# A change to a kernel

A Trainium2 kernel in raw Bass. Each change is traced through the code before it is run; then its result is given, and at the end why.

## The inputs

The reference program's inputs, by name, type and shape:

~~~text
L0_attn_a_x: float32 [32, 256, 128]
L0_attn_a_Wq: float32 [128, 128]
L0_attn_a_Wk: float32 [128, 128]
L0_attn_a_Wq2: float32 [128, 128]
L0_attn_a_Wk2: float32 [128, 128]
L0_attn_a_Wv: float32 [128, 128]
L0_attn_a_Wproj: float32 [128, 128]
L0_attn_b_W_charge: float32 [1, 128]
L0_attn_b_b_charge: float32 [1]
L0_attn_b_W_shell: float32 [64, 128]
L0_attn_b_b_shell: float32 [64]
L0_attn_b_omega: float32 [32, 64]
L0_attn_b_rff_bias: float32 [32]
L0_attn_b_W_combine: float32 [64, 320]
L0_attn_b_W_v: float32 [128, 128]
L0_attn_b_b_v: float32 [128]
L0_attn_b_W_out: float32 [128, 128]
L0_attn_b_b_out: float32 [128]
L0_attn_b_log_temp: float32 []
L0_ffn_centroids: float32 [8, 128]
L0_ffn_ln_g: float32 [128]
L0_ffn_ln_b: float32 [128]
L0_ffn_w1: float32 [8, 128, 512]
L0_ffn_b1: float32 [8, 512]
L0_ffn_w2: float32 [8, 512, 128]
L0_ffn_b2: float32 [8, 128]
~~~

## The kernel

This version passes the check below. Parts that the changes do not touch are left out, as marked.

~~~python
import math
from contextlib import ExitStack
import concourse.bass as bass
from concourse import mybir
F32 = mybir.dt.float32
BF16 = mybir.dt.bfloat16
I32 = mybir.dt.int32
U32 = mybir.dt.uint32
ALU = mybir.AluOpType
ACT = mybir.ActivationFunctionType
AX = mybir.AxisListType
P = 128
D = 128
B, T = 32, 256
TOKENS = B * T
TILES = TOKENS // P
PER = T // P
H = 16
DH = D // H
E = 8
# ... lines 21 to 23 left out
SLOTS = CAP // P
SHELL, RFF, ORDER = 64, 32, 4
# ... lines 26 to 28 left out
GROUP = 4
PASSES = 8
CANDS = 15
# ... lines 32 to 35 left out
ROOM = 1
def wait_apart(eng, semaphore, value, passed):
    eng.wait_ge(semaphore, value)
    eng.sem_inc(passed, 1)
class Chain:
    def __init__(self, eng, sem):
        self.eng, self.sem, self.n = eng, sem, 0
    def __call__(self, ins):
        self.n += 1
        ins.then_inc(self.sem, 1)
        self.eng.wait_ge(self.sem, self.n)
def phase(nc, body, *args):
    used = []
    def sem(name):
        used.append(nc.alloc_semaphore(name))
        return used[-1]
# ... lines 52 to 54 left out
def build(nc, d):
    with ExitStack() as whole:
        def keep(name, shape, dt=F32):
            return whole.enter_context(nc.sbuf_tensor(name, shape, dt))
        k = {
            "x": keep("x", [P, TILES, D]),
            "ident": keep("ident", [P, P]),
# ... lines 62 to 64 left out
            "scores": keep("scores", [P, E, TILES]),
        }
        norm_rows = nc.dram_tensor("norm_rows", (TOKENS, D), F32, kind="Internal").ap()
        ffn_rows = nc.dram_tensor("ffn_rows", (TOKENS, D), F32, kind="Internal").ap()
# ... lines 69 to 79 left out
def load_x(nc, sem, d, k):
# ... lines 81 to 85 left out
    with nc.Block() as block:
        @block.sync
        def _(sp):
            for q in range(loads):
                part = slice(q * TILES // loads, (q + 1) * TILES // loads)
                sp.dma_start(k["x"][:, part, :], x_dram[:, part, :]).then_inc(loaded[q], 16)
            sp.dma_start(k["ident"][:], d["c_ident"]).then_inc(ident_loaded, 16)
# ... lines 93 to 99 left out
def statistics(nc, sem, k, tag, twice=False):
    with ExitStack() as ctx:
        def sb(name, shape, dt=F32):
            return ctx.enter_context(nc.sbuf_tensor(f"{name}_{tag}", shape, dt))
# ... lines 104 to 114 left out
        with nc.Block() as block:
            @block.vector
            def _(dve):
                link = Chain(dve, step)
                link(dve.memset(eps[:], EPS))
                link(dve.tensor_tensor(moment[:], halves[:, :, 2], halves[:, :, 5], ALU.add))
                link(dve.tensor_tensor(gap[:], halves[:, :, 1], halves[:, :, 4], ALU.subtract))
                link(dve.tensor_tensor(msum[:], halves[:, :, 1], halves[:, :, 4], ALU.add))
                link(dve.tensor_tensor(gap2[:], gap[:], gap[:], ALU.mult))
                dve.scalar_tensor_tensor(var[:], gap2[:], D / 4.0, moment[:], ALU.mult, ALU.add).then_inc(var_done, 1)
                dve.wait_ge(std_done, 1)
                link(dve.reciprocal(k["rstd"][:], std[:]))
                link(dve.scalar_tensor_tensor(k["shift"][:], msum[:], -0.5, k["rstd"][:], ALU.mult, ALU.mult))
                if twice:
                    link(dve.tensor_tensor(gap[:], var[:], k["rstd"][:], ALU.mult))
                    link(dve.tensor_tensor(var[:], gap[:], k["rstd"][:], ALU.mult))
                    dve.tensor_scalar(k["rstd_1"][:], k["rstd"][:], 1.0, None, ALU.add).then_inc(var_done, 1)
                    dve.wait_ge(std_done, 2)
                    link(dve.reciprocal(gap2[:], std[:]))
                    link(dve.tensor_tensor(k["rstd_2"][:], k["rstd"][:], gap2[:], ALU.mult))
                    link(dve.tensor_tensor(k["shift_2"][:], k["shift"][:], gap2[:], ALU.mult))
            @block.scalar
            def _(act):
                act.wait_ge(step, 1)
                for n in range(2 if twice else 1):
                    act.wait_ge(var_done, n + 1)
                    if n:
                        act.wait_ge(step, 9)
# ... lines 143 to 181 stand in the diff
        v_done = sem("aa_v_done")
        v_copied = sem("aa_v_copied")
# ... lines 184 to 474 stand in the diff
    NB = 4
    with ExitStack() as ctx:
        def sb(name, shape, dt=F32):
            return ctx.enter_context(nc.sbuf_tensor(f"{name}_{tag}", shape, dt))
        def ps(name):
            return ctx.enter_context(nc.psum_tensor(f"{name}_{tag}", [P, 512], F32))
        k = {**k, "rstd_1": sb("rstd_1", [P, TILES]), "rstd_2": sb("rstd_2", [P, TILES]), "shift_2": sb("shift_2", [P, TILES])}
        statistics(nc, sem, k, tag, twice=True)
        gain = sb("gain", [P, D])
        bias = sb("bias", [P, D])
        cent = sb("cent", [P, E])
        raw = [sb(f"raw{i}", [P, GROUP, D]) for i in range(2)]
        gained = [sb(f"gained{i}", [P, GROUP, D]) for i in range(2)]
        norm = [sb(f"norm{i}", [P, GROUP, D]) for i in range(NB)]
        norm_t = [sb(f"norm_t{i}", [P, GROUP, P]) for i in range(2)]
        p_t = [ps(f"p_t{i}") for i in range(2)]
        p_sc = ps("p_sc")
        loaded = sem(f"gb_loaded_{tag}")
        raw_done = sem(f"raw_done_{tag}")
        gained_done = sem(f"gained_done_{tag}")
        norm_done = sem(f"norm_done_{tag}")
        stored = [sem(f"norm_stored{i}_{tag}") for i in range(NB)]
        turned = sem(f"turned_{tag}")
# ... lines 498 to 501 left out
        rows = norm_rows.rearrange("(n p) d -> p n d", p=P)
        def plan(eng, turn):
            with eng.Fori(0, steps // NB - 1) as i:
# ... lines 505 to 508 left out
        def at(n, count=1):
            return slice(n, n + count) if isinstance(n, int) else bass.ds(n, count)
        with nc.Block() as block:
            @block.sync
            def _(sp):
                for counter in (gained_done, norm_done, copied, scored):
                    sp.sem_inc(counter, 2)
                for counter in stored:
                    sp.sem_inc(counter, ROOM)
                sp.sem_inc(turned, NB)
                sp.dma_start(gain[:], d["L0_ffn_ln_g"].rearrange("(a d) -> a d", a=1).broadcast_to([P, D])).then_inc(loaded, 16)
                sp.dma_start(bias[:], d["L0_ffn_ln_b"].rearrange("(a d) -> a d", a=1).broadcast_to([P, D])).then_inc(loaded, 16)
                sp.dma_start(cent[:], d["centroids_t"]).then_inc(loaded, 16)
                def turn(g, b, i):
                    sp.wait_ge(norm_done, g + 3)
                    sp.dma_start(rows[:, at(GROUP * g, GROUP), :], norm[b][:]).then_inc(stored[b], 16)
                plan(sp, turn)
                for counter in stored:
                    sp.wait_ge(counter, ROOM + 16 * (steps // NB))
            @block.vector
            def _(dve):
                dve.wait_ge(loaded, 48)
                def turn(g, b, i):
                    dve.wait_ge(gained_done, g + 1)
                    for j in range(GROUP):
                        n = GROUP * g + j
                        dve.tensor_scalar(raw[b % 2][:, j, :], k["x"][:, at(n), :].rearrange("p a e -> p (a e)"), k["rstd_2"][:, at(n)],
                                          k["shift_2"][:, at(n)], ALU.mult, ALU.add).then_inc(raw_done, 1)
                    dve.wait_ge(raw_done, GROUP * g + GROUP)
                    dve.wait_ge(norm_done, g + 1)
                    dve.tensor_tensor(gained[b % 2][:], raw[b % 2][:], gain[:, None, :].broadcast_to([P, GROUP, D]),
                                      ALU.mult).then_inc(gained_done, 1)
                plan(dve, turn)
                dve.wait_ge(scored, steps + 2)
                dve.tensor_copy(k["scores"][:, :, :], p_sc[:, :].rearrange("p (n e) -> p e n", e=E)).then_inc(kept, 1)
            @block.gpsimd
            def _(pool):
                pool.wait_ge(loaded, 48)
                def turn(g, b, i):
                    pool.wait_ge(gained_done, g + 3)
                    pool.wait_ge(stored[b], ROOM + 16 * i)
                    pool.wait_ge(turned, g + 1)
                    pool.tensor_tensor(norm[b][:], gained[b % 2][:], bias[:, None, :].broadcast_to([P, GROUP, D]),
                                       ALU.add).then_inc(norm_done, 1)
                plan(pool, turn)
            @block.tensor
            def _(pe):
                pe.wait_ge(loaded, 48)
                def turn_rows(g, b):
                    pe.wait_ge(norm_done, g + 3)
                    pe.wait_ge(copied, g + 1)
                    for j in range(GROUP):
                        mm = pe.transpose(p_t[b % 2][:, j * P:(j + 1) * P], norm[b % NB][:, j, :], k["ident"][:])
                    mm.then_inc(turned, 1)
                turn_rows(0, 0)
                def turn(g, b, i):
                    if not isinstance(g, int) or g < steps - 1:
                        turn_rows(g + 1, b + 1)
                    pe.wait_ge(copied, g + 3)
                    for j in range(GROUP):
                        mm = pe.matmul(p_sc[:, at((GROUP * g + j) * E, E)], norm_t[b % 2][:, j, :], cent[:],
                                       start=True, stop=True)
                    mm.then_inc(scored, 1)
                plan(pe, turn)
            @block.scalar
            def _(act):
                def turn(g, b, i):
                    act.wait_ge(turned, g + NB + 1)
                    act.wait_ge(scored, g + 1)
                    act.activation(norm_t[b % 2][:], p_t[b % 2][:, :].rearrange("p (j q) -> p j q", j=GROUP),
                                   ACT.Identity).then_inc(copied, 1)
                    act.wait_ge(raw_done, GROUP * g + GROUP)
                    for j in range(GROUP):
                        n = GROUP * g + j
                        xs = k["x"][:, at(n), :].rearrange("p a e -> p (a e)")
                        act.activation(xs, xs, ACT.Identity, bias=k["shift"][:, at(n)],
                                       scale=k["rstd_1"][:, at(n)]).then_inc(x_done, 1)
                plan(act, turn)
def experts(nc, sem, d, k, norm_rows, ffn_rows, layer):
    tag = f"e{layer}"
    CHUNKS = 8
    per = TILES // CHUNKS
    SPAN = TILES // 4
    with ExitStack() as ctx:
        def sb(name, shape, dt=F32):
            return ctx.enter_context(nc.sbuf_tensor(f"{name}_{tag}", shape, dt))
        def ps(name):
            return ctx.enter_context(nc.psum_tensor(f"{name}_{tag}", [P, 512], F32))
# ... lines 597 to 599 left out
        before = sb("before", [P, P], BF16)
# ... lines 601 to 634 left out
        index = [sb(f"index{i}", [P, SLOTS], U32) for i in range(3)]
# ... lines 636 to 639 left out
        rows = [sb(f"rows{i}", [P, SLOTS, D]) for i in range(2)]
# ... lines 641 to 696 left out
        with nc.Block() as block:
# ... lines 698 to 788 left out
                    link(dve.tensor_tensor(s[:], k["scores"][:, at, :].rearrange("p a n -> p (a n)"), avail[:], ALU.min))
# ... lines 790 to 831 left out
            def _(pe):
                pe.wait_ge(consts, 16 * 7)
                pe.wait_ge(sv, 3)
                def turn(e, par, half):
                    seek, lists, compute = does(e)
                    c = e - 2
                    def turn_rows(h):
# ... lines 839 to 843 left out
                        for j in range(4):
                            mm = pe.transpose(p_t[:, j * P:(j + 1) * P], rows[par][:, 4 * h + j, :], k["ident"][:])
# ... lines 846 to 853 left out
                    def down(t):
# ... lines 855 to 857 left out
                        for f in range(FC):
                            mm = pe.matmul(p_y[t // 4][:, (t % 4) * D:(t % 4 + 1) * D], hid[:, f, t * P:(t + 1) * P], w2[par][:, f, :],
# ... lines 860 to 862 left out
                    def list_chunk(l, n):
# ... lines 864 to 866 left out
                        for j in range(per):
                            t = n * per + j
                            mm = pe.matmul(p_idx, lane_of[:, n, :, j], tile_of[:, :, t], start=(t == 0), stop=(t == TILES - 1))
# ... lines 870 to 901 left out
                    for n in range(PASSES):
                        for q in range(TILES // SPAN):
                            if q % 2 == 0:
                                pe.wait_ge(reached, 2 * PASSES * e + 2 * n + q // 2 + 1)
                            mm = pe.matmul(p_cnt[:, 0:SPAN * CANDS], ones[:],
# ... lines 907 to 923 left out
            def _(act):
                def turn(e, par, half):
# ... lines 926 to 929 left out
                    later = not isinstance(e, int) or c > 0
# ... lines 931 to 982 left out
                def turn(e, par, half):
                    _, lists, compute = does(e)
                    if lists:
                        gather(lists[0], 1 - par, half - 1 + par)
                    for l in lists[1:]:
                        gather(l, par, half)
                    if compute:
                        scatter(e - 2, par, half)
# ... lines 991 to 996 left out
    per = TILES // steps
# ... lines 998 to 1003 left out
        rows = rows_dram.rearrange("(n p) d -> p n d", p=P)
# ... lines 1005 to 1029 left out
def attention_b(nc, sem, d, k):
    with ExitStack() as outer:
        def keep(name, shape, dt=F32):
            return outer.enter_context(nc.sbuf_tensor(f"{name}_ab", shape, dt))
# ... lines 1034 to 1039 left out
def features(nc, d, k, sem, values, phases, powers, decay):
    W = FEAT + D
    steps = TILES // GROUP
    with ExitStack() as ctx:
        def sb(name, shape, dt=F32):
            return ctx.enter_context(nc.sbuf_tensor(f"{name}_fe", shape, dt))
        def ps(name):
            return ctx.enter_context(nc.psum_tensor(f"{name}_fe", [P, 512], F32))
# ... lines 1048 to 1072 left out
        product = sem("fe_weight_product")
# ... lines 1074 to 1076 left out
        turned = [sem(f"fe_turned{i}") for i in range(2)]
# ... lines 1078 to 1089 left out
        def at(n, count=1):
# ... lines 1091 to 1121 left out
                def turn(g, par, i, more):
                    if more:
                        turn_rows(g + 1, 1 - par, i + par)
                    pe.wait_ge(copied[par], ROOM + i + 1)
                    pe.wait_ge(kept, ROOM + 4 * g)
                    for j in range(GROUP):
                        mm = pe.matmul(p_f[par][j // 2][:, (j % 2) * 256:(j % 2) * 256 + W], a_t[par][:, j, :], w_all[:],
                                       start=True, stop=True)
                    mm.then_inc(made[par], 1)
# ... lines 1131 to 1139 left out
                def normalise(g, par, i):
                    act.wait_ge(turned[par], ROOM + i)
                    for j in range(GROUP):
                        n = GROUP * g + j
                        act.activation(a[par][:, j, :], k["x"][:, at(n), :].rearrange("p a e -> p (a e)"), ACT.Identity,
                                       bias=k["shift"][:, at(n)], scale=k["rstd"][:, at(n)]).then_inc(a_done, 1)
                normalise(0, 0, 0)
                def turn(g, par, i, more):
                    if more:
                        normalise(g + 1, 1 - par, i + par)
                    act.wait_ge(turned[par], ROOM + i + 1)
                    act.wait_ge(made[par], ROOM + i)
                    act.activation(a_t[par][:], p_t[par][:, :].rearrange("p (j q) -> p j q", j=GROUP),
                                   ACT.Identity).then_inc(copied[par], 1)
# ... lines 1154 to 1205 left out
def attend(nc, d, k, sem, values, phases, powers, decay):
    KC = 3
    with ExitStack() as ctx:
        def sb(name, shape, dt=F32):
            return ctx.enter_context(nc.sbuf_tensor(f"{name}_at", shape, dt))
        def ps(name):
            return ctx.enter_context(nc.psum_tensor(f"{name}_at", [P, 512], F32))
# ... lines 1213 to 1238 left out
        v_done = sem("at_v_done")
# ... lines 1240 to 1251 left out
        y_done = sem("at_y_done")
# ... lines 1253 to 1266 left out
        def at(n, count=1):
# ... lines 1268 to 1303 left out
                def turn(g, par):
                    if there(g + 2):
                        products(g + 2, par)
                    if there(g + 1):
                        values_and_bias(g + 1, 1 - par)
# ... lines 1309 to 1325 left out
                def scores(g, par):
                    pe.wait_ge(phi_copied, ROOM + g + 1)
                    pe.wait_ge(l_done, 2 * g + 2)
                    pe.matmul(p_s[par][:, 0:P], phi_t[par][:, 0:P], phi_t[par][:, 0:P], start=True, stop=False)
                    pe.matmul(p_s[par][:, 0:P], ident_b[:], bar[:], start=False, stop=True)
                    pe.matmul(p_s[par][:, P:2 * P], phi_t[par][:, P:T], phi_t[par][:, 0:P], start=True, stop=True)
                    pe.matmul(p_s[par][:, 2 * P:3 * P], phi_t[par][:, P:T], phi_t[par][:, P:T], start=True, stop=False)
                    pe.matmul(p_s[par][:, 2 * P:3 * P], ident_b[:], bar[:], start=False, stop=True).then_inc(s_done, 1)
# ... lines 1334 to 1345 left out
                def output(g, par):
                    pe.wait_ge(o_copied, ROOM + g + 1)
                    pe.wait_ge(x_done, 2 * PER + 2 * g)
                    for t in range(PER):
                        mm = pe.matmul(p_y[:, t * D:(t + 1) * D], o_t[par][:, t * P:(t + 1) * P], w_out[:], start=True, stop=True)
                    mm.then_inc(y_done, 1)
# ... lines 1352 to 1355 left out
                def turn(g, par):
                    if there(g + 1):
                        combine(g + 1, 1 - par)
                    if there(g + 2):
                        turn_products(g + 2, par)
                    turn_probs(g, par)
                    if there(g + 1):
                        scores(g + 1, 1 - par)
                    if there(g - 1):
                        output(g - 1, 1 - par)
                    mix(g, par)
# ... lines 1367 to 1394 left out
                def turn(g, par):
                    exponentials(g, par)
                    if there(g + 1):
                        copy_phi(g + 1, 1 - par)
                    if there(g + 2):
                        copy_products(g + 2, par)
                    copy_o(g, par)
# ... lines 1402 to 1430 left out
                def turn(g, par):
                    copy_probs(g, par)
                    if there(g + 1):
                        logits(g + 1, 1 - par)
                    if there(g - 1):
                        add(g - 1, 1 - par)
# ... lines 1437 to 1466 left out
    keys = (np.arange(1, CANDS + 1, dtype=np.uint64) << 28).astype(np.uint32)
# ... lines 1468 to 1485 left out
    scale = math.sqrt(2.0 / (2 * RFF)) * math.sqrt(math.exp(-0.5))
# ... lines 1487 to 1507 left out
~~~

## The check

Each version is built for the chip and then run in the instruction-level simulator with its race detector on. The run must end, and the outputs must be finite and agree with the reference within bounds. A version can fail by a data race, a semaphore race, a deadlock, NaN or inf, wrong values, a read of memory that it has not written, or a refusal by the build. The simulator fills memory that was never written with NaN and refuses most reads of bytes that still belong to an earlier tile. The race detector takes semaphore waits and drains, with what follows from them, as order. Queue order serves between TensorE's matmuls and transposes, except in the row-tile case below; on another engine it does not order a compute instruction's write after an earlier compute instruction's read, whatever the distance. It also counts as data races, when nothing orders them, two engines on one PSUM bank and 32-partition quadrant, reads included; two matmuls from different row tiles of one tiling mode into one bank and quadrant; and two Pool instructions in which different Q7 cores both read or both write the same 16 partitions, the cores being counted from each operand's start partition. A wait on an engine's compute instruction covers its earlier compute instructions. Most reads of SBUF or PSUM bytes last written under another tensor's name are refused, padding included.

## Change 1, to the kernel above

~~~diff
--- before.py
+++ after.py
@@ -143,39 +143,44 @@
                     act.activation(std[:], var[:], ACT.Sqrt, bias=eps[:], scale=1.0 / D).then_inc(std_done, 1)
 def attention_a(nc, sem, d, k):
     QUADS = H // 4
-    PAIRS = H // 2
-    FH = DH * DH
+    HALVES = QUADS // 2
+    KINDS = 2
+    STEPS = 3 * HALVES
+    BLOCKS = [(0, 0), (0, 1), (1, 1)]
+    GROUPS = [(keys, queries, half) for keys, queries in BLOCKS for half in range(HALVES)]
+    DIAGONAL = [n for n, (keys, queries, half) in enumerate(GROUPS) if keys == queries]
+    MASKS = len(DIAGONAL)
+    ROOMS = 3
     with ExitStack() as ctx:
         def sb(name, shape, dt=F32):
             return ctx.enter_context(nc.sbuf_tensor(f"{name}_aa", shape, dt))
-        def ps(name):
-            return ctx.enter_context(nc.psum_tensor(f"{name}_aa", [P, 512], F32))
-        w_qk = sb("w_qk", [P, 4, D])
+        def ps(name, shape):
+            return ctx.enter_context(nc.psum_tensor(f"{name}_aa", shape, F32))
+        w_qk = sb("w_qk", [P, 2, QUADS, KINDS, 32])
         w_v = sb("w_v", [P, D])
         w_proj = sb("w_proj", [P, D])
         rope = sb("rope", [P, PER, 2, DH])
         causal = sb("causal", [P, P])
+        own = sb("own", [P, 4])
         xn = sb("xn", [P, PER, D])
         xn_t = sb("xn_t", [P, T])
-        straight = sb("straight", [P, PER, 4 * H, 2, DH // 2])
-        crossed = sb("crossed", [P, PER, 4 * H, 2, DH // 2])
-        roped = sb("roped", [P, PER, 4, H, DH])
-        feat_q = sb("feat_q", [P, PER, H, DH, DH])
-        feat_k = sb("feat_k", [P, PER, H, DH, DH])
-        q_t = [sb(f"q_t{i}", [P, H, T]) for i in range(2)]
-        k_t = [sb(f"k_t{i}", [P, PAIRS, T]) for i in range(2)]
+        straight = sb("straight", [P, PER, 4 * H, DH])
+        crossed = sb("crossed", [P, PER, 4 * H, DH])
+        roped = sb("roped", [P, PER, 2, HALVES, P])
+        q_t = [sb(f"q_t{i}", [P, HALVES, 4, T]) for i in range(2)]
+        k_t = [sb(f"k_t{i}", [P, HALVES, T]) for i in range(2)]
         v = [sb(f"v{i}", [P, PER, QUADS * (4 * 32 + DH)]) for i in range(2)]
-        kv = sb("kv", [P, H, 32])
-        patt = [sb(f"patt{i}", [P, 4, P]) for i in range(4)]
+        first = [sb(f"first{i}", [P, 2, 4 * P]) for i in range(2)]
+        patt = [sb(f"patt{i}", [P, 2, 4, P]) for i in range(2)]
         z_t = sb("z_t", [P, T])
-        p_turn = [ps(f"p_turn{i}") for i in range(2)]
-        p_patt = [ps(f"p_patt{i}") for i in range(2)]
-        p_misc = ps("p_misc")
-        p_kv = ps("p_kv")
-        p_z = [ps(f"p_z{i}") for i in range(PER)]
+        p_first = [ps(f"p_first{i}", [P, 512]) for i in range(2)]
+        p_second = [ps(f"p_second{i}", [P, 512]) for i in range(ROOMS)]
+        p_turn = ps("p_turn", [P, 512])
+        p_misc = ps("p_misc", [P, 512])
+        p_z = ps("p_z", [P, 512])
         weights = sem("aa_weights_loaded")
-        cleared = sem("aa_cleared")
-        cleared_odd = sem("aa_cleared_odd")
+        cleared = sem("aa_values_cleared")
+        own_done = sem("aa_own_rows_done")
         xn_done = sem("aa_xn_done")
         xt_done = sem("aa_xt_done")
         xt_copied = sem("aa_xt_copied")
@@ -184,291 +189,309 @@
         proj_done = sem("aa_projections_done")
         terms_done = sem("aa_rotation_terms_done")
         roped_done = sem("aa_roped_done")
-        feat_q_done = sem("aa_query_features_done")
-        feat_k_done = sem("aa_key_features_done")
-        feat_turned = sem("aa_features_turned")
-        feat_copied = sem("aa_features_copied")
-        kv_done = sem("aa_kv_done")
-        kv_copied = sem("aa_kv_copied")
-        p_done = sem("aa_pattern_done")
+        turned = sem("aa_turned")
+        q_spread = sem("aa_queries_spread")
+        k_copied = sem("aa_keys_copied")
+        first_done = sem("aa_first_scores_done")
+        second_done = sem("aa_second_scores_done")
+        first_copied = sem("aa_first_scores_copied")
+        patt_done = sem("aa_pattern_done")
         masked = sem("aa_masked")
         z_done = sem("aa_z_done")
         z_copied = sem("aa_z_copied")
         y_done = sem("aa_y_done")
         x_added = sem("aa_x_added")
         measured = sem("aa_x_measured")
-        TURNS = [("k", 0, 0), ("k", 0, 1), ("q", 0, 0), ("q", 0, 1), ("k", 1, 0), ("k", 1, 1), ("q", 1, 0), ("q", 1, 1)]
-        NT = len(TURNS)
-        U = QUADS * PER
         def plan(eng, turn):
-            with eng.Fori(0, (B - 2) // 2) as i:
+            turn(0, 0, 3)
+            with eng.Fori(0, (B - 4) // 2) as i:
                 for par in range(2):
-                    turn(2 * i + par, par, True, True)
-            turn(B - 2, 0, True, False)
-            turn(B - 1, 1, False, False)
+                    turn(2 * i + 1 + par, 1 - par, 3)
+            turn(B - 3, 1, 2)
+            turn(B - 2, 0, 1)
+            turn(B - 1, 1, 0)
         def at(n, count=1):
             return slice(n, n + count) if isinstance(n, int) else bass.ds(n, count)
+        def later(g):
+            return not isinstance(g, int) or g > 0
         with nc.Block() as block:
             @block.sync
             def _(sp):
-                for counter in (xt_done, xt_copied, kv_done, y_done, z_copied, feat_copied, v_done):
-                    sp.sem_inc(counter, ROOM)
-                sp.sem_inc(z_done, 4)
-                sp.sem_inc(masked, 2)
-                sp.sem_inc(x_added, 2)
-                sp.dma_start(w_qk[:], d["w_qk"]).then_inc(weights, 16)
+                for s in range(4):
+                    side, kind = s // 2, s % 2
+                    sp.dma_start(w_qk[:, side, :, kind, :], d["w_qk"][:, s, :].rearrange("p (q e) -> p q e", q=QUADS)).then_inc(weights, 16)
                 sp.dma_start(w_v[:], d["w_v_t"]).then_inc(weights, 16)
                 sp.dma_start(w_proj[:], d["w_proj_t"]).then_inc(weights, 16)
                 sp.dma_start(rope[:], d["c_rope"]).then_inc(weights, 16)
                 sp.dma_start(causal[:], d["c_causal"]).then_inc(weights, 16)
             @block.gpsimd
             def _(pool):
-                for t in (v[0], v[1], q_t[0]):
+                for t in v:
                     pool.memset(t[:], 0.0).then_inc(cleared, 1)
-                def prepare(g):
-                    for t in range(PER):
-                        pool.wait_ge(terms_done, 2 * PER * g + 2 * t + 2)
-                        if not isinstance(g, int) or g > 0:
-                            pool.wait_ge(feat_q_done, PER * g)
-                            pool.wait_ge(feat_k_done, PER * g)
-                        r = roped[:, t, :, :, :].rearrange("p s h (a e) -> p (s h) a e", a=2)
-                        for half in range(2):
-                            pool.tensor_tensor(r[:, :, half, :], straight[:, t, :, half, :], crossed[:, t, :, 1 - half, :],
-                                               ALU.add).then_inc(roped_done, 1)
-                        pool.wait_ge(roped_done, 2 * PER * g + 2 * t + 2)
-                        if not isinstance(g, int) or g > 0:
-                            pool.wait_ge(feat_turned, NT * g)
-                            pool.wait_ge(kv_done, ROOM + g)
-                        pool.tensor_tensor(feat_k[:, t, :, :, :], roped[:, t, 2, :, :, None].broadcast_to([P, H, DH, DH]),
-                                           roped[:, t, 3, :, None, :].broadcast_to([P, H, DH, DH]), ALU.mult).then_inc(feat_k_done, 1)
-                prepare(0)
-                def turn(g, par, more, more2):
+                pool.wait_ge(weights, 128)
+                def add(g, t):
+                    pool.wait_ge(terms_done, 3 * (PER * g + t + 1))
+                    if later(g):
+                        pool.wait_ge(turned, 2 * g)
+                    pool.tensor_tensor(roped[:, t, :, :, :].rearrange("p s h e -> p (s h e)"), straight[:, t, :, :].rearrange("p s e -> p (s e)"),
+                                       crossed[:, t, :, :].rearrange("p s e -> p (s e)"), ALU.add).then_inc(roped_done, 1)
+                def mask(g, n):
+                    for b in range(2):
+                        pool.wait_ge(patt_done, 2 * (STEPS * g + n) + b + 1)
+                        pool.tensor_tensor(patt[n % 2][:, b, :, :], patt[n % 2][:, b, :, :], causal[:, None, :].broadcast_to([P, 4, P]),
+                                           ALU.mult).then_inc(masked, 1)
+                add(0, 0)
+                add(0, 1)
+                add(1, 0)
+                def turn(g, par, more):
+                    mask(g, 0)
                     if more:
-                        prepare(g + 1)
+                        add(g + 1, 1)
+                    mask(g, 1)
+                    mask(g, 4)
+                    mask(g, 5)
+                    if more >= 2:
+                        add(g + 2, 0)
                 plan(pool, turn)
             @block.scalar
             def _(act):
                 def normalise(g):
-                    act.wait_ge(xt_done, ROOM + g)
+                    if later(g):
+                        act.wait_ge(xt_done, g)
                     for t in range(PER):
                         n = PER * g + t
                         act.activation(xn[:, t, :], k["x"][:, at(n), :].rearrange("p a e -> p (a e)"), ACT.Identity,
                                        bias=k["shift"][:, at(n)], scale=k["rstd"][:, at(n)]).then_inc(xn_done, 1)
                 def copy_xt(g):
-                    act.wait_ge(xt_done, ROOM + g + 1)
-                    act.wait_ge(v_done, ROOM + g)
+                    act.wait_ge(xt_done, g + 1)
+                    if later(g):
+                        act.wait_ge(v_done, g)
                     act.activation(xn_t[:], p_misc[:, 0:T], ACT.Identity).then_inc(xt_copied, 1)
                 def copy_v(g, par):
-                    act.wait_ge(v_done, ROOM + g + 1)
+                    act.wait_ge(v_done, g + 1)
                     for t in range(PER):
                         spread = v[par][:, t, :].rearrange("p (q r) -> p q r", q=QUADS)[:, :, 0:4 * 32]
                         act.activation(spread.rearrange("p q (c w) -> p q c w", c=4)[:, :, :, 0:DH],
                                        p_misc[:, T + t * P:T + (t + 1) * P].rearrange("p (q c e) -> p q c e", q=QUADS, e=DH),
                                        ACT.Identity).then_inc(v_copied, 1)
-                def copy_feat(g, par, n):
-                    side, t, half = TURNS[n]
-                    act.wait_ge(feat_turned, NT * g + n + 1)
-                    cols = slice(t * P, (t + 1) * P)
-                    src = p_turn[n % 2][:, :].rearrange("p (m q) -> p m q", m=PAIRS // 2)
-                    if side == "k":
-                        act.activation(k_t[par][:, half * PAIRS // 2:(half + 1) * PAIRS // 2, cols], src, ACT.Identity).then_inc(feat_copied, 1)
-                    else:
-                        for odd in range(2):
-                            rows = slice(odd * FH, (odd + 1) * FH)
-                            heads = slice(half * H // 2 + odd, (half + 1) * H // 2, 2)
-                            ins = act.activation(q_t[par][rows, heads, cols], src[rows], ACT.Identity)
-                        ins.then_inc(feat_copied, 1)
+                def spread_queries(g, par, pads):
+                    act.wait_ge(turned, 2 * g + 1)
+                    for j in pads:
+                        act.activation(q_t[par][:, :, j, :], p_turn[:, :].rearrange("p (h q) -> p h q", h=HALVES), ACT.Identity,
+                                       scale=own[:, j:j + 1]).then_inc(q_spread, 1)
+                def copy_keys(g, par):
+                    act.wait_ge(turned, 2 * g + 2)
+                    act.activation(k_t[par][:], p_turn[:, :].rearrange("p (h q) -> p h q", h=HALVES), ACT.Identity).then_inc(k_copied, 1)
+                def copy_first(g, n):
+                    for b in range(2):
+                        unit = 2 * (STEPS * g + n) + b
+                        act.wait_ge(first_done, unit + 1)
+                        if later(g) or n >= 2:
+                            act.wait_ge(patt_done, unit - 3)
+                        act.activation(first[n % 2][:, b, :], p_first[b][:], ACT.Identity).then_inc(first_copied, 1)
+                def copy_z(g):
+                    act.wait_ge(z_done, STEPS * (g + 1))
+                    if later(g):
+                        act.wait_ge(y_done, g)
+                    act.activation(z_t[:], p_z[:, 0:T], ACT.Identity).then_inc(z_copied, 1)
+                act.wait_ge(own_done, 1)
                 normalise(0)
                 copy_xt(0)
+                normalise(1)
                 act.wait_ge(cleared, 2)
                 copy_v(0, 0)
-                act.wait_ge(cleared, 3)
-                act.wait_ge(cleared_odd, 1)
-                for n in range(NT):
-                    copy_feat(0, 0, n)
-                normalise(1)
-                def turn(g, par, more, more2):
-                    act.wait_ge(kv_done, ROOM + g + 1)
-                    act.wait_ge(z_done, 4 + U * g)
-                    act.activation(kv[:], p_kv[:, :].rearrange("p (h e) -> p h e", e=32), ACT.Identity).then_inc(kv_copied, 1)
+                spread_queries(0, 0, range(4))
+                copy_xt(1)
+                copy_keys(0, 0)
+                normalise(2)
+                def turn(g, par, more):
+                    copy_first(g, 0)
+                    if later(g):
+                        copy_z(g - 1)
+                    copy_first(g, 1)
+                    copy_first(g, 2)
                     if more:
-                        copy_xt(g + 1)
+                        spread_queries(g + 1, 1 - par, (0, 1))
+                    copy_first(g, 3)
+                    if more:
+                        spread_queries(g + 1, 1 - par, (2, 3))
+                    copy_first(g, 4)
+                    if more:
                         copy_v(g + 1, 1 - par)
-                        for n in range(NT):
-                            copy_feat(g + 1, 1 - par, n)
-                    if more2:
-                        normalise(g + 2)
+                        copy_keys(g + 1, 1 - par)
+                    if more >= 2:
+                        copy_xt(g + 2)
+                    copy_first(g, 5)
+                    if more >= 3:
+                        normalise(g + 3)
                 plan(act, turn)
+                copy_z(B - 1)
             @block.vector
             def _(dve):
-                dve.memset(q_t[1][:], 0.0).then_inc(cleared_odd, 1)
-                dve.wait_ge(weights, 80)
+                dve.tensor_reduce(own[:], k["ident"][:].rearrange("p (r j e) -> p j r e", r=4, j=4), AX.XY, ALU.add).then_inc(own_done, 1)
+                dve.wait_ge(weights, 128)
                 def rotate(g, t):
                     dve.wait_ge(proj_done, PER * g + t + 1)
-                    if not isinstance(g, int) or g > 0:
-                        dve.wait_ge(roped_done, 2 * PER * g)
-                    src = p_turn[t][:, :].rearrange("p (s e) -> p s e", e=DH)
-                    for n, dst in enumerate((straight, crossed)):
-                        dve.tensor_tensor(dst[:, t, :, :, :].rearrange("p s a e -> p s (a e)"), src,
-                                          rope[:, t, n, None, :].broadcast_to([P, 4 * H, DH]), ALU.mult).then_inc(terms_done, 1)
-                def features(g, t):
-                    dve.wait_ge(roped_done, 2 * PER * g + 2 * t + 2)
-                    if not isinstance(g, int) or g > 0:
-                        dve.wait_ge(feat_turned, NT * g)
-                    dve.tensor_tensor(feat_q[:, t, :, :, :], roped[:, t, 0, :, :, None].broadcast_to([P, H, DH, DH]),
-                                      roped[:, t, 1, :, None, :].broadcast_to([P, H, DH, DH]), ALU.mult).then_inc(feat_q_done, 1)
-                def mask(g, u):
-                    dve.wait_ge(p_done, U * g + u + 1)
-                    dve.wait_ge(z_done, U * g + u + 1)
-                    dve.tensor_tensor(patt[u % 4][:], p_patt[u % 2][:, :].rearrange("p (h q) -> p h q", q=P),
-                                      causal[:, None, :].broadcast_to([P, 4, P]), ALU.mult).then_inc(masked, 1)
-                rotate(0, 0)
-                rotate(0, 1)
-                features(0, 0)
-                features(0, 1)
-                def turn(g, par, more, more2):
-                    mask(g, 0)
-                    mask(g, 1)
-                    if more:
-                        rotate(g + 1, 0)
-                        rotate(g + 1, 1)
-                    mask(g, 2)
-                    mask(g, 3)
-                    if more:
-                        features(g + 1, 0)
-                    mask(g, 4)
-                    mask(g, 5)
-                    if more:
-                        features(g + 1, 1)
-                    mask(g, 6)
-                    mask(g, 7)
-                    dve.wait_ge(z_done, 4 + U * g + U)
-                    dve.wait_ge(y_done, ROOM + g)
-                    for t in range(PER):
-                        dve.tensor_copy(z_t[:, t * P:(t + 1) * P], p_z[t][:, 0:P]).then_inc(z_copied, 1)
-                    dve.wait_ge(y_done, ROOM + g + 1)
+                    if later(g):
+                        dve.wait_ge(roped_done, PER * (g - 1) + t + 1)
+                    src = p_turn[:, :].rearrange("p (s e) -> p s e", e=DH)
+                    dve.tensor_tensor(straight[:, t, :, :], src, rope[:, t, 0, None, :].broadcast_to([P, 4 * H, DH]),
+                                      ALU.mult).then_inc(terms_done, 1)
+                    for a in range(2):
+                        here, there = slice(a * DH // 2, (a + 1) * DH // 2), slice((1 - a) * DH // 2, (2 - a) * DH // 2)
+                        dve.tensor_tensor(crossed[:, t, :, there], src[:, :, here], rope[:, t, 1, None, here].broadcast_to([P, 4 * H, DH // 2]),
+                                          ALU.mult).then_inc(terms_done, 1)
+                def product(g, n):
+                    for b in range(2):
+                        unit = 2 * (STEPS * g + n) + b
+                        dve.wait_ge(first_copied, unit + 1)
+                        dve.wait_ge(second_done, unit + 1)
+                        if b == 0 and (later(g) or n >= 2):
+                            dve.wait_ge(z_done, STEPS * g + n - 1)
+                        dve.tensor_tensor(patt[n % 2][:, b, :, :].rearrange("p h q -> p (h q)"), p_second[(2 * n + b) % ROOMS][:],
+                                          first[n % 2][:, b, :], ALU.mult).then_inc(patt_done, 1)
+                def add_x(g):
+                    dve.wait_ge(y_done, g + 1)
                     xs = k["x"][:, at(PER * g, PER), :]
                     dve.scalar_tensor_tensor(xs, p_misc[:, 0:T].rearrange("p (t e) -> p t e", t=PER), 1.0 / (DH * DH),
                                              xs, ALU.mult, ALU.add).then_inc(x_added, 1)
-                    dve.wait_ge(x_added, g + 3)
+                    dve.wait_ge(x_added, g + 1)
                     for t in range(PER):
                         dve.bn_stats(k["halves"][:, at(PER * g + t), :].rearrange("p a s -> p (a s)"),
                                      k["x"][:, at(PER * g + t), :].rearrange("p a e -> p (a e)")).then_inc(measured, 1)
+                rotate(0, 0)
+                rotate(0, 1)
+                rotate(1, 0)
+                def turn(g, par, more):
+                    product(g, 0)
+                    if more:
+                        rotate(g + 1, 1)
+                    product(g, 1)
+                    product(g, 2)
+                    if later(g):
+                        add_x(g - 1)
+                    product(g, 3)
+                    product(g, 4)
+                    product(g, 5)
+                    if more >= 2:
+                        rotate(g + 2, 0)
                 plan(dve, turn)
+                add_x(B - 1)
             @block.tensor
             def _(pe):
-                pe.wait_ge(weights, 80)
-                def transposes(g):
+                pe.wait_ge(weights, 128)
+                def turn_xn(g):
                     pe.wait_ge(xn_done, PER * g + PER)
-                    pe.wait_ge(x_added, g + 1)
+                    if later(g):
+                        pe.wait_ge(v_copied, PER * g)
                     for t in range(PER):
                         mm = pe.transpose(p_misc[:, t * P:(t + 1) * P], xn[:, t, :], k["ident"][:])
                     mm.then_inc(xt_done, 1)
-                def projections(g):
-                    pe.wait_ge(xt_copied, ROOM + g + 1)
-                    for t in range(PER):
-                        if not isinstance(g, int) or g > 0:
-                            pe.wait_ge(feat_copied, ROOM + NT * g - PER + t + 1)
-                        pe.matmul(p_turn[t][:], xn_t[:, t * P:(t + 1) * P], w_qk[:].rearrange("p s e -> p (s e)"),
-                                  start=True, stop=True).then_inc(proj_done, 1)
+                def projection(g, t):
+                    pe.wait_ge(xt_copied, g + 1)
+                    if t:
+                        pe.wait_ge(terms_done, 3 * (PER * g + 1))
+                    elif later(g):
+                        pe.wait_ge(k_copied, g)
+                    pe.matmul(p_turn[:], xn_t[:, t * P:(t + 1) * P], w_qk[:].rearrange("p s q n e -> p (s q n e)"),
+                              start=True, stop=True).then_inc(proj_done, 1)
                 def values(g):
-                    pe.wait_ge(xt_copied, ROOM + g + 1)
+                    pe.wait_ge(xt_copied, g + 1)
+                    if not isinstance(g, int) or g > 1:
+                        pe.wait_ge(x_added, g - 1)
                     for t in range(PER):
                         mm = pe.matmul(p_misc[:, T + t * P:T + (t + 1) * P], xn_t[:, t * P:(t + 1) * P], w_v[:],
                                        start=True, stop=True)
                     mm.then_inc(v_done, 1)
-                def turn_features(g, n):
-                    side, t, half = TURNS[n]
-                    if side == "k":
-                        pe.wait_ge(feat_k_done, PER * g + t + 1)
-                        src = feat_k
+                def turn_side(g, side):
+                    pe.wait_ge(roped_done, PER * g + PER)
+                    if side:
+                        pe.wait_ge(q_spread, 4 * g + 4)
+                    for half in range(HALVES):
+                        for t in range(PER):
+                            at_col = (half * PER + t) * P
+                            mm = pe.transpose(p_turn[:, at_col:at_col + P], roped[:, t, side, half, :], k["ident"][:])
+                    mm.then_inc(turned, 1)
+                def scores(g, par, n):
+                    keys, queries, half = GROUPS[n]
+                    unit = 2 * (STEPS * g + n)
+                    if n == 0:
+                        pe.wait_ge(q_spread, 4 * g + 4)
+                        pe.wait_ge(k_copied, g + 1)
+                    if later(g) or n > 0:
+                        pe.wait_ge(first_copied, unit)
+                    for kind in range(KINDS):
+                        for b in range(2):
+                            rows = slice(32 * (2 * b + kind), 32 * (2 * b + kind) + 32)
+                            if kind and (later(g) or unit + b > 2):
+                                pe.wait_ge(patt_done, unit + b - 2)
+                            out = p_second[(2 * n + b) % ROOMS] if kind else p_first[b]
+                            pe.matmul(out[:], k_t[par][rows, half, keys * P:(keys + 1) * P],
+                                      q_t[par][rows, half, :, queries * P:(queries + 1) * P],
+                                      start=True, stop=True).then_inc(second_done if kind else first_done, 1)
+                def z(g, par, n):
+                    keys, queries, half = GROUPS[n]
+                    if keys == queries:
+                        pe.wait_ge(masked, 2 * (MASKS * g + DIAGONAL.index(n) + 1))
                     else:
-                        pe.wait_ge(feat_q_done, PER * g + t + 1)
-                        src = feat_q
-                    if n < PER:
-                        pe.wait_ge(terms_done, 2 * PER * g + 2 * n + 2)
-                    else:
-                        pe.wait_ge(feat_copied, ROOM + NT * g + n - 1)
-                    flat = src[:, t, :, :, :].rearrange("p h i j -> p (h i j)")
-                    for m in range(PAIRS // 2):
-                        pair = half * PAIRS // 2 + m
-                        mm = pe.transpose(p_turn[n % 2][:, m * P:(m + 1) * P], flat[:, pair * P:(pair + 1) * P], k["ident"][:])
-                    mm.then_inc(feat_turned, 1)
-                def keys_and_values(g, par):
-                    pe.wait_ge(v_copied, PER * g + PER)
-                    pe.wait_ge(feat_k_done, PER * g + PER)
-                    flat = feat_k[:, 0, :, :, :].rearrange("p h i j -> p (h i j)")
-                    if not isinstance(g, int) or g > 0:
-                        pe.wait_ge(kv_copied, g)
-                    for m in range(PAIRS):
-                        mm = pe.matmul(p_kv[:, m * 64:(m + 1) * 64], flat[:, m * P:(m + 1) * P],
-                                       v[par][:, 0, m * 64:(m + 1) * 64], start=True, stop=True)
-                    mm.then_inc(kv_done, 1)
-                def pattern(g, par, u):
-                    quad, t = u // PER, u % PER
-                    pe.wait_ge(masked, U * g + u + 1)
-                    cols = slice(t * P, (t + 1) * P)
-                    for m in range(2):
-                        pair = 2 * quad + m
-                        mm = pe.matmul(p_patt[u % 2][:, m * 2 * P:(m + 1) * 2 * P], k_t[par][:, pair, cols],
-                                       q_t[par][:, 2 * pair:2 * pair + 2, cols], start=True, stop=True)
-                    mm.then_inc(p_done, 1)
-                def z(g, par, u):
-                    quad, t = u // PER, u % PER
-                    pe.wait_ge(masked, 2 + U * g + u + 1)
-                    if u == 0:
-                        pe.wait_ge(z_copied, ROOM + PER * g)
-                    if u == 1:
-                        pe.wait_ge(kv_copied, g + 1)
-                    for c in range(4):
-                        h = 4 * quad + c
-                        out = p_z[t][32 * c:32 * c + 32, 0:P]
-                        first, final = quad == 0, quad == QUADS - 1
-                        mm = pe.matmul(out, v[par][:, t, 32 * h:32 * h + 32], patt[u % 4][:, c, :], start=first,
-                                       stop=final and t == 0)
-                        if t:
-                            mm = pe.matmul(out, kv[:, h, :], q_t[par][:, h, P:T], start=False, stop=final)
+                        pe.wait_ge(patt_done, 2 * (STEPS * g + n + 1))
+                    if n == 0:
+                        pe.wait_ge(v_copied, PER * g + PER)
+                        if later(g):
+                            pe.wait_ge(z_copied, g)
+                    for b in range(2):
+                        for c in range(4):
+                            h = 4 * (2 * half + b) + c
+                            begins = keys == 0 and half == 0 and b == 0
+                            ends = keys == queries and half == HALVES - 1 and b == 1
+                            mm = pe.matmul(p_z[32 * c:32 * c + 32, queries * P:(queries + 1) * P], v[par][:, keys, 32 * h:32 * h + 32],
+                                           patt[n % 2][:, b, c, :], start=begins, stop=ends)
                     mm.then_inc(z_done, 1)
                 def output(g):
-                    pe.wait_ge(z_copied, ROOM + PER * g + PER)
-                    pe.wait_ge(v_copied, PER * min(g + 2, B) if isinstance(g, int) else PER * g + 2 * PER)
+                    pe.wait_ge(z_copied, g + 1)
+                    pe.wait_ge(xt_copied, min(g + 3, B) if isinstance(g, int) else g + 3)
                     for t in range(PER):
                         mm = pe.matmul(p_misc[:, t * P:(t + 1) * P], z_t[:, t * P:(t + 1) * P], w_proj[:], start=True, stop=True)
                     mm.then_inc(y_done, 1)
-                transposes(0)
-                projections(0)
+                turn_xn(0)
+                projection(0, 0)
+                projection(0, 1)
                 values(0)
-                for n in range(NT):
-                    turn_features(0, n)
-                def turn(g, par, more, more2):
-                    keys_and_values(g, par)
-                    pe.wait_ge(feat_copied, ROOM + NT * g + NT)
-                    pattern(g, par, 0)
+                turn_side(0, 0)
+                turn_xn(1)
+                turn_side(0, 1)
+                projection(1, 0)
+                def turn(g, par, more):
+                    scores(g, par, 0)
+                    if later(g):
+                        z(g - 1, 1 - par, 5)
                     if more:
-                        transposes(g + 1)
-                    pattern(g, par, 1)
+                        projection(g + 1, 1)
+                    scores(g, par, 1)
+                    z(g, par, 0)
+                    if later(g):
+                        output(g - 1)
+                    scores(g, par, 2)
+                    z(g, par, 1)
                     if more:
-                        projections(g + 1)
-                    z(g, par, 0)
-                    pattern(g, par, 2)
+                        turn_side(g + 1, 0)
+                    scores(g, par, 3)
+                    z(g, par, 2)
                     if more:
                         values(g + 1)
-                    z(g, par, 1)
-                    pattern(g, par, 3)
-                    z(g, par, 2)
-                    for u in range(4, U):
-                        pattern(g, par, u)
-                        if more:
-                            turn_features(g + 1, u - 4)
-                        z(g, par, u - 1)
+                    scores(g, par, 4)
+                    z(g, par, 3)
                     if more:
-                        turn_features(g + 1, 4)
-                    z(g, par, U - 1)
-                    if more:
-                        for n in range(5, NT):
-                            turn_features(g + 1, n)
-                    output(g)
+                        turn_side(g + 1, 1)
+                    if more >= 2:
+                        turn_xn(g + 2)
+                    scores(g, par, 5)
+                    z(g, par, 4)
+                    if more >= 2:
+                        projection(g + 2, 0)
                 plan(pe, turn)
+                z(B - 1, 1, 5)
+                output(B - 1)
 def normalise_for_experts(nc, sem, d, k, norm_rows, layer):
     tag = f"n{layer}"
     steps = TILES // GROUP
~~~

### Trace

1. Hunks in order.
 - Constants: HALVES=2, KINDS=2, STEPS=6, six GROUPS, DIAGONAL=[0,1,4,5], MASKS=4, ROOMS=3.
 - Tensors: `w_qk`, `own`, `roped`, `q_t`, `k_t`, `first`, `patt` are new or reshaped; the feature tensors and `kv` go.
 - PSUM: `p_first`×2, `p_second`×3, `p_turn`, `p_misc`, `p_z`.
 - Semaphores: the feature and kv counters are replaced, and the sync pre-increments go.
 - `plan` now has three tail turns.
 - Every engine body is rewritten: loads, Pool add/mask, ACT copies, DVE rotate/product/add_x, PE projection/scores/z/output.

2. Space. PSUM is 2+3+1+1+1 = 8 banks of 2 KiB, exactly the partition. In SBUF, `q_t` falls from 32 KiB to 16 KiB and two 8 KiB feature tensors go, while `first` adds 8 KiB, so the total shrinks.

3. Is the layout still right? The projection columns are side, quad, kind, 4 heads × 8. `roped[:, t, side, half, :]` therefore transposes to partition 64b+32·kind+8j+e. Scores take rows `32*(2*b+kind)`, which matches. `w_qk` side = s//2 keeps s=0,1 as queries and 2,3 as keys, as the old feature products did. The product of two 8-long dots equals the old 64-long feature dot.

4. Rotation. For a=0 `here`=0:4 and `there`=4:8; for a=1 they swap. Thus `crossed` holds src[other half]·rope[other half] at the destination, and the flat add equals the old half-swapped add. Three increments per rotate match `3 * (PER * g + t + 1)`.

5. Does any read meet unwritten bytes? `own` sums ident over r and e: own[p,j] is 1 for p's head slot, else 0. ACT waits `own_done`. Four spreads write every row and j of `q_t`, with zeros elsewhere, so the lost memset is not needed. `v` is cleared under `cleared` ≥ 2. The DMAs number 4+4, giving 128. The ident load wait lies in left-out lines, but PE already reads ident behind the same block boundary.

6. Plan: turn 0, then the loop gives g=1..28 with parities 1,0,..., then 29, 30, 31 with more = 2, 1, 0. g+1, g+2, g+3 exist exactly where they are used.

7. Preamble as a deadlock question. PE: xn(0), proj(0,0), proj(0,1) after terms 3, values(0), side0 after roped 2, xn(1) after v_copied 2, side1 after q_spread 4, proj(1,0) after k_copied 1. ACT: normalise 0, copy_xt 0, normalise 1, copy_v 0, spread, copy_xt 1, copy_keys, normalise 2. Each wait looks to something earlier on the peer. Pool add(1,0) needs terms 9 and turned 2, both reachable.

8. `p_second`, u=12g+2n+b. Room u%3 was last used by u-3, and the wait `unit + b - 2` means product u-3 has finished. Units 0 and 3 use row tiles 32 and 96 in one bank. The product at 0 waited `second_done` ≥ 1, so the two matmuls are semaphore-ordered. 12 mod 3 is 0, so rooms continue across g. `p_first[b]` always uses row tile 64b and waits `first_copied` ≥ unit. Could the shared `first_done` mislead a reader when tiles 0 and 64 overlap? The Trainium skill's tensor-engine page says concurrent tile MATMULs end in program order, so the count names the right unit.

9. `first[n%2][b]`: the copy at u waits `patt_done` ≥ u-3, so its reader u-4 is done. `patt`: product at b=0 waits `z_done` ≥ 6g+n-1, so z n-2 is done. Its Pool mask preceded that z through `masked`. `masked` increments 8 per g, and `2 * (MASKS * g + index + 1)` agrees.

10. `p_z` accumulation. Queries 0 start at n=0,b=0 and stop at n=1,b=1. Queries 1 start at n=2,b=0 and stop at n=5,b=1. The Trainium skill's PSUM page says a starting matmul clears bits over bank × quadrant. The n=2 start clears bits of queries 0 only after that sum is complete, and its data stay. z(g,0) waits `z_copied` ≥ g. The unmasked groups are keys 0, queries 1, wholly causal.

11. `p_misc`, turn g. output(g-1) waits `xt_copied` ≥ g+2, covering copy_xt(g+1) and the earlier copy_v(g). values(g+1) waits `x_added` ≥ g, so add_x(g-1) has read. turn_xn(g+2) waits `v_copied` ≥ 2g+4. Tail question: output(30) has its wait capped at 32, met in ACT turn 29, while copy_v(31) comes in turn 30. z(31,0) on PE already waited `v_copied` ≥ 64, which orders it. For output(31) against add_x(30)'s read: z(31,5) waits masks of products issued after add_x(30) on DVE, so that closes too.

12. `p_turn`. rotate(g+1,0) precedes projection(g+1,1) by terms. rotate(g+1,1) precedes side 0 through roped ≥ 2g+4. Four spreads precede side 1, and copy_keys(g+1) precedes projection(g+2,0). `roped` reuse waits turned ≥ 2g+2 or 2g+4. `straight` and `crossed` reuse waits the matching add.

13. Middle turn g=10 for a cycle. scores0, z(9,5), proj(11,1), scores1, z0 (mask 0, copy_z(9) after copy_first 0), output(9), scores2, z1, side0 (Pool add(11,1) after mask 0), scores3, z2, values(11) (add_x(9) follows product 2), scores4, z3, side1 (q_spread 48 precedes copy_first 4), xn(12), scores5, z4, proj(12,0). ACT copy_xt(12) follows copy_v and copy_keys, all already issued on PE. No cycle appears. `q_t[1-par]` and `k_t[1-par]` are rewritten only after `turned`, behind scores(9).

14. x and ends: add_x(g) follows normalise(g) through the whole chain, and bn_stats waits `x_added` ≥ g+1. `z_t` reuse waits `y_done`. ACT finishes with copy_z(31) at z_done 192, which PE supplies before output(31).

15. Operands. K=32 operands start at 0/32/64/96, which the skill allows. Pool touches only SBUF from partition 0. DVE product takes one PSUM input. The `tensor_reduce` argument order cannot be checked from printed lines.

16. No fault stands. The riskiest new access is the three-room `p_second` written from alternate row tiles, closed by `pe.wait_ge(patt_done, unit + b - 2)`. A builder objection to row tile 96 or to the reduce call remains a small risk. The forecast is a pass.

Verdict before the run: it passes the check (chance of passing: 82 in 100).

### Result

The version passed the check. It also gave the right result on a Trainium2 chip.

## Why change 1 passed

A near version failed with a data race:

~~~text
PsumBankConflict: PSUM bank conflict (core 0): PE WRITE(p_second0_aa) and the earlier PE WRITE(p_second0_aa) both use PSUM bank 2, partitions 0-31, and nothing orders them: the earlier instruction is PE instruction #20 and engine PE is only synchronized with PE instructions through #19. PSUM collision: two Tensor Engine matmuls from different row tiles (stationary operands at SBUF partitions 32 and 96, tiling mode 32x128) write the same PSUM bank quadrant (partitions 0-127 and 0-127) without ordering. The PE array runs different row tiles of one tiling mode concurrently; on trn2 this is NRT error 1004 (PSUM_COLLISION) at 4 or more fp32 columns per matmul and silently wrong sums at 1-2 column [cut]
~~~

From that version to this one:

~~~diff
--- before.py
+++ after.py
@@ -424,5 +424,5 @@
                         for b in range(2):
                             rows = slice(32 * (2 * b + kind), 32 * (2 * b + kind) + 32)
-                            if kind and (later(g) or n > 1):
+                            if kind and (later(g) or unit + b > 2):
                                 pe.wait_ge(patt_done, unit + b - 2)
                             out = p_second[(2 * n + b) % ROOMS] if kind else p_first[b]
~~~

The easiest place to break is the rotation of `p_second` over ROOMS = 3 while the row tile alternates with b. The second score of unit u = 2n + b (g = 0) goes to room u mod 3. Unit 0 uses rows 32 to 63; unit 3 (n = 1, b = 1) uses rows 96 to 127 and returns to room 0. Row tiles of one mode run concurrently, and the Trainium skill's PSUM page says two TensorE writes from different row tiles into one bank and quadrant collide, so queue order is not enough.

`if kind and (later(g) or unit + b > 2)` makes unit 3 execute `pe.wait_ge(patt_done, unit + b - 2)`, here patt_done >= 1. Product 0 signals that only after its own `second_done` >= 1, so unit 0's matmul has finished and been read.

The near version's `n > 1` skipped this wait at n = 1. Its message names exactly that pair: `p_second0_aa`, stationary operands at partitions 32 and 96. Units 1 and 2 fill rooms 1 and 2 for the first time and need no wait; from n = 2 on both conditions wait. The passing run and the correct chip result agree with this.

The trace in hindsight. The forecast was right. Step 8 decided it: it took units 0 and 3, named row tiles 32 and 96, and closed the pair through `patt_done` and product 0's wait on `second_done` >= 1, the very pair of the near version's message. The result settles step 15's doubt about the `tensor_reduce` arguments and step 16's about row tile 96. Step 5 rested on left-out lines for the load of `ident`, which the new DVE reduce reads with no printed wait in this block.

To carry over. When TensorE matmuls rotate through PSUM rooms while their row tile changes, find the first unit that returns to a used room and check that the guard on the wait starts at that unit, not at the next loop step.
